# Projection start-up and batch overlap, finer split of the attention-value products, and the first batch's masks moved to another engine

A Trainium2 kernel in raw Bass, reviewed for correctness before it was run.

## The reference

~~~python
import numpy as np
import jax
import jax.numpy as jnp
def _softmax(x, axis=-1):
    return jax.nn.softmax(x, axis=axis)
def _gelu(x):
    return jax.nn.gelu(x, approximate=True)
def _silu(x):
    return jax.nn.silu(x)
def _sigmoid(x):
    return jax.nn.sigmoid(x)
def _layernorm(x, axis=-1, eps=1e-5):
    m = jnp.mean(x, axis=axis, keepdims=True)
    v = jnp.var(x, axis=axis, keepdims=True)
    return (x - m) / jnp.sqrt(v + eps)
def _scatter_add(tgt, idx, src, axis=0):
    return tgt.at[idx].add(src)
def _segment_sum(src, seg, n):
    return jax.ops.segment_sum(src, seg, n)
kernel_name = 'mk_adj_resnorm_d1_adj_512_bc9177'
def setup_inputs(seed: int = 0):
    np.random.seed(seed)
    _w = jnp.asarray
    def _rec_inputs():
        import jax
        import jax.numpy as jnp
        _gk = jax.random.key(seed)
        x = 7.22e-05 + 1 * jax.random.normal(jax.random.fold_in(_gk, 1), (16, 1024, 512), jnp.float32)
        _w = (1.0 + jnp.arange(1024, dtype=jnp.float32)) ** -0.5
        _w = _w / _w.mean()
        _pij = jnp.clip(0.00390625 * _w[:, None] * _w[None, :], 0.0, 1.0)
        _a = jax.random.uniform(jax.random.fold_in(_gk, 2), (16, 1024, 1024)) < _pij
        adj = _a.astype(jnp.int32)
        return x, adj
    x, adj = _rec_inputs()
    def _L0_gnn_setup():
        import jax, jax.numpy as jnp
        import numpy as np
        EMBED_DIM = 512
        N_HEADS = 8
        HEAD_DIM = EMBED_DIM // N_HEADS
        NEG_INF = -1000000000.0
        key = jax.random.key(seed)
        ks = jax.random.split(key, 10)
        bs, n_agents = (64, 256)
        inputs = jax.random.normal(ks[0], (bs, n_agents, EMBED_DIM), dtype=jnp.float32)
        adj = jax.random.randint(ks[1], (bs, n_agents, n_agents), 0, 2, dtype=jnp.int32)
        s = 1.0 / np.sqrt(EMBED_DIM)
        Wq = jax.random.normal(ks[2], (EMBED_DIM, EMBED_DIM), dtype=jnp.float32) * s
        Wk = jax.random.normal(ks[3], (EMBED_DIM, EMBED_DIM), dtype=jnp.float32) * s
        Wv = jax.random.normal(ks[4], (EMBED_DIM, EMBED_DIM), dtype=jnp.float32) * s
        Wo = jax.random.normal(ks[5], (EMBED_DIM, EMBED_DIM), dtype=jnp.float32) * s
        bq = jnp.zeros((EMBED_DIM,), jnp.float32)
        bk = jnp.zeros((EMBED_DIM,), jnp.float32)
        bv = jnp.zeros((EMBED_DIM,), jnp.float32)
        bo = jnp.zeros((EMBED_DIM,), jnp.float32)
        return {'inputs': inputs, 'adj': adj, 'Wq': Wq, 'bq': bq, 'Wk': Wk, 'bk': bk, 'Wv': Wv, 'bv': bv, 'Wo': Wo, 'bo': bo}
    _L0_gnn_all = _L0_gnn_setup()
    _L0_gnn_in = {k: v for k, v in _L0_gnn_all.items() if k in ('Wq', 'bq', 'Wk', 'bk', 'Wv', 'bv', 'Wo', 'bo', )}
    del _L0_gnn_all
    return {
        "x": x,
        "adj": adj,
        "L0_gnn_Wq": _L0_gnn_in["Wq"],
        "L0_gnn_bq": _L0_gnn_in["bq"],
        "L0_gnn_Wk": _L0_gnn_in["Wk"],
        "L0_gnn_bk": _L0_gnn_in["bk"],
        "L0_gnn_Wv": _L0_gnn_in["Wv"],
        "L0_gnn_bv": _L0_gnn_in["bv"],
        "L0_gnn_Wo": _L0_gnn_in["Wo"],
        "L0_gnn_bo": _L0_gnn_in["bo"],
    }
def reference(x, adj, L0_gnn_Wq, L0_gnn_bq, L0_gnn_Wk, L0_gnn_bk, L0_gnn_Wv, L0_gnn_bv, L0_gnn_Wo, L0_gnn_bo):
    import jax
    import jax.numpy as jnp
    def _L0_gnn_ref(inputs, adj, Wq, bq, Wk, bk, Wv, bv, Wo, bo):
        import jax, jax.numpy as jnp
        import numpy as np
        EMBED_DIM = 512
        N_HEADS = 8
        HEAD_DIM = EMBED_DIM // N_HEADS
        NEG_INF = -1000000000.0
        bs, n, _ = inputs.shape
        q = (inputs @ Wq + bq).reshape(bs, n, N_HEADS, HEAD_DIM)
        k = (inputs @ Wk + bk).reshape(bs, n, N_HEADS, HEAD_DIM)
        v = (inputs @ Wv + bv).reshape(bs, n, N_HEADS, HEAD_DIM)
        logits = jnp.einsum('bqhd,bkhd->bhqk', q, k) / np.sqrt(HEAD_DIM)
        mask = (adj > 0)[:, None, :, :]
        logits = jnp.where(mask, logits, NEG_INF)
        attn = jax.nn.softmax(logits, axis=-1)
        out = jnp.einsum('bhqk,bkhd->bqhd', attn, v).reshape(bs, n, EMBED_DIM)
        out = out @ Wo + bo
        return jax.nn.relu(out)
    x = _layernorm(x + _L0_gnn_ref(x, adj, L0_gnn_Wq, L0_gnn_bq, L0_gnn_Wk, L0_gnn_bk, L0_gnn_Wv, L0_gnn_bv, L0_gnn_Wo, L0_gnn_bo), axis=-1)
    return x
_drawn_inputs = setup_inputs
def setup_inputs(seed=0):
    import zlib
    import numpy as np
    out = dict(_drawn_inputs(seed))
    spreads = {'L0_gnn_bq': (0.0, 0.348),
     'L0_gnn_bk': (0.0, 0.8),
     'L0_gnn_bv': (0.0, 0.1),
     'L0_gnn_bo': (0.0, 0.1)}
    factors = {}
    for name, (base, spread) in spreads.items():
        noise = np.random.default_rng([zlib.crc32(name.encode()), seed]).standard_normal(out[name].shape)
        drawn = base * np.exp(spread * noise) if base else spread * noise
        out[name] = jnp.asarray(drawn.astype(out[name].dtype))
    for name, factor in factors.items():
        out[name] = (out[name] * factor).astype(out[name].dtype)
    return out
~~~

## The kernel before

This version passed the check below.

~~~python
import concourse.bass as bass
from concourse import mybir
from contextlib import ExitStack
F32 = mybir.dt.float32
F32R = mybir.dt.float32r
BF16 = mybir.dt.bfloat16
I32 = mybir.dt.int32
ALU = mybir.AluOpType
ACT = mybir.ActivationFunctionType
P = 128
BATCH, N, D = 16, 1024, 512
HEADS = 8
HD = D // HEADS
PAIRS = HEADS // 2
KD = D // P
QT = N // P
HALF = 512
SCALE = HD ** -0.5
MASKED = -1e30
LN_EPS = 1e-5
def project(nc, x, wq, bq, wk, bk, wv, bv, qk_parts, v_all):
    XT_ITEMS, QK_ITEMS, V_ITEMS = QT, 2 * PAIRS * 2, QT
    ITEMS = XT_ITEMS + QK_ITEMS + V_ITEMS
    SPLITS = XT_ITEMS + QK_ITEMS
    BANKS = 8
    with ExitStack() as ctx:
        def sb(name, shape, dt):
            return ctx.enter_context(nc.sbuf_tensor(name, shape, dt))
        def sem(name):
            return ctx.enter_context(nc.semaphore(name))
        w_raw = sb("w_raw", [P, 3, KD, D], F32)
        w_hi = sb("w_hi", [P, 3, KD, D], F32R)
        w_lo = sb("w_lo", [P, 3, KD, D], F32R)
        bias_qk = sb("bias_qk", [P, 2, PAIRS], F32)
        bias_v = sb("bias_v", [P, D], F32)
        ident = sb("ident", [P, P], F32)
        x_in = sb("x_in", [P, QT, D], F32)
        xt_hi = sb("xt_hi", [P, KD, N], F32R)
        xt_lo = sb("xt_lo", [P, KD, N], F32R)
        out_hi = sb("out_hi", [P, 2, N], F32R)
        out_lo = sb("out_lo", [P, 2, N], F32R)
        out_v = sb("out_v", [P, 2, D], F32)
        bank = [ctx.enter_context(nc.psum_tensor(f"bank{n}", [P, HALF], F32)) for n in range(BANKS)]
        w_in = sem("w_in")
        w_hi_done = sem("w_hi_done")
        w_lo_done = sem("w_lo_done")
        ident_zero = sem("ident_zero")
        ident_done = sem("ident_done")
        x_loaded = sem("x_loaded")
        filled = sem("filled")
        hi_done = sem("hi_done")
        emptied = sem("emptied")
        qk_free = [sem(f"qk_free{n}") for n in range(2)]
        v_free = [sem(f"v_free{n}") for n in range(2)]
        block = ctx.enter_context(nc.Block())
        @block.gpsimd
        def _(pool):
            nc.gpsimd.memset(ident[:, :], 0.0).then_inc(ident_zero, 1)
            pool.wait_ge(ident_zero, 1)
            nc.gpsimd.affine_select(out=ident[:, :], in_=ident[:, :], compare_op=ALU.not_equal, fill=1.0,
                                    base=0, pattern=[[-1, P]], channel_multiplier=1).then_inc(ident_done, 1)
            pool.dma_start(x_in[:, :, :], x[0, :, :].rearrange("(t p) d -> p t d", p=P)).then_inc(x_loaded, 16)
            with pool.Fori(1, BATCH) as b:
                pool.wait_ge(filled, b * ITEMS - (ITEMS - XT_ITEMS))
                pool.dma_start(x_in[:, :, :],
                               x[bass.ds(b, 1), :, :].rearrange("o (t p) d -> p (o t) d", p=P)).then_inc(x_loaded, 16)
        @block.sync
        def _(sp):
            for n, w in enumerate((wq, wk, wv)):
                sp.dma_start(w_raw[:, n, :, :], w.rearrange("(k p) n -> p k n", p=P)).then_inc(w_in, 16)
            with nc.allow_non_contiguous_dma(reason="512 bias values, once"):
                for n, v in enumerate((bq, bk)):
                    sp.dma_start(bias_qk[:, n, :], v.rearrange("(g p) -> p g", p=P)).then_inc(w_in, 16)
            sp.dma_start(bias_v[:, :], bv.rearrange("(a n) -> a n", a=1).to_broadcast([P, D])).then_inc(w_in, 16)
            with sp.Fori(0, BATCH) as b:
                for g in range(2 * PAIRS):
                    which, pair = g // PAIRS, g % PAIRS
                    sp.wait_ge(emptied, b * ITEMS + (XT_ITEMS + 2 * g + 2))
                    for part, src in enumerate((out_hi, out_lo)):
                        sp.dma_start(qk_parts[bass.ds(b, 1), 2 * which + part, pair * P:(pair + 1) * P, :]
                                     .rearrange("o p n -> p (o n)").bitcast(F32),
                                     src[:, g % 2, :].bitcast(F32)).then_inc(qk_free[g % 2], 16)
                for t in range(V_ITEMS):
                    sp.wait_ge(emptied, b * ITEMS + (SPLITS + t + 1))
                    sp.dma_start(v_all[bass.ds(b, 1), t * P:(t + 1) * P, :].rearrange("o p n -> p (o n)"),
                                 out_v[:, t % 2, :]).then_inc(v_free[t % 2], 16)
            for n in range(2):
                sp.wait_ge(qk_free[n], 32 + BATCH * PAIRS * 32)
                sp.wait_ge(v_free[n], 16 + BATCH * V_ITEMS // 2 * 16)
        @block.tensor
        def _(pe):
            pe.wait_ge(ident_done, 1)
            pe.wait_ge(w_hi_done, 3)
            pe.wait_ge(w_lo_done, 3)
            def product(out, parts):
                terms = [(a, b, k) for a, b in ((0, 0), (0, 1), (1, 0)) for k in range(KD)]
                for n, (a, b, k) in enumerate(terms):
                    lhs, rhs = parts(a, b, k)
                    last = nc.tensor.matmul(out, lhs, rhs, start=n == 0, stop=n == len(terms) - 1)
                last.then_inc(filled, 1)
            xt, w = (xt_hi, xt_lo), (w_hi, w_lo)
            with pe.Fori(0, BATCH) as b:
                pe.wait_ge(x_loaded, b * 16 + 16)
                for t in range(XT_ITEMS):
                    for k in range(KD):
                        last = nc.tensor.transpose(bank[t][:, k * P:(k + 1) * P], x_in[:, t, k * P:(k + 1) * P],
                                                   ident[:, :])
                    last.then_inc(filled, 1)
                for n in range(QK_ITEMS):
                    item = XT_ITEMS + n
                    which, pair, half = n // (2 * PAIRS), n // 2 % PAIRS, n % 2
                    pe.wait_ge(emptied, b * ITEMS + max(item - BANKS + 1, (half + 1) * XT_ITEMS // 2))
                    product(bank[item % BANKS][:, :],
                            lambda i, j, k: (w[i][:, which, k, pair * P:(pair + 1) * P],
                                             xt[j][:, k, half * HALF:(half + 1) * HALF]))
                for t in range(V_ITEMS):
                    item = SPLITS + t
                    pe.wait_ge(emptied, b * ITEMS + (item - BANKS + 1))
                    product(bank[item % BANKS][:, :],
                            lambda i, j, k: (xt[i][:, k, t * P:(t + 1) * P], w[j][:, 2, k, :]))
                pe.wait_ge(emptied, b * ITEMS + ITEMS)
                pe.nop(nofuse=True)
        @block.scalar
        def _(act):
            for n in range(3):
                act.wait_ge(w_in, 6 * 16)
                nc.scalar.activation(w_hi[:, n, :, :], w_raw[:, n, :, :], ACT.Copy).then_inc(w_hi_done, 1)
            for n in range(2):
                act.nop().then_inc(qk_free[n], 32)
            with act.Fori(0, BATCH) as b:
                for t in range(XT_ITEMS):
                    act.wait_ge(filled, b * ITEMS + (t + 1))
                    nc.scalar.activation(xt_hi[:, :, t * P:(t + 1) * P],
                                         bank[t][:, :].rearrange("p (k n) -> p k n", k=KD),
                                         ACT.Copy).then_inc(hi_done, 1)
                for n in range(QK_ITEMS):
                    item = XT_ITEMS + n
                    g, half = n // 2, n % 2
                    which, pair = g // PAIRS, g % PAIRS
                    if half == 0:
                        act.wait_ge(qk_free[g % 2], b * (PAIRS * 32) + (g // 2 + 1) * 32)
                    act.wait_ge(filled, b * ITEMS + (item + 1))
                    nc.scalar.activation(out_hi[:, g % 2, half * HALF:(half + 1) * HALF], bank[item % BANKS][:, :],
                                         ACT.Identity, bias=bias_qk[:, which, pair:pair + 1]).then_inc(hi_done, 1)
        @block.vector
        def _(dve):
            dve.wait_ge(w_in, 6 * 16)
            for n in range(3):
                dve.wait_ge(w_hi_done, n + 1)
                nc.vector.tensor_tensor(w_lo[:, n, :, :], w_raw[:, n, :, :], w_hi[:, n, :, :].bitcast(F32),
                                        ALU.subtract).then_inc(w_lo_done, 1)
            for n in range(2):
                dve.nop().then_inc(v_free[n], 16)
            with dve.Fori(0, BATCH) as b:
                for t in range(XT_ITEMS):
                    dve.wait_ge(hi_done, b * SPLITS + (t + 1))
                    nc.vector.tensor_tensor(xt_lo[:, :, t * P:(t + 1) * P],
                                            bank[t][:, :].rearrange("p (k n) -> p k n", k=KD),
                                            xt_hi[:, :, t * P:(t + 1) * P].bitcast(F32),
                                            ALU.subtract).then_inc(emptied, 1)
                for n in range(QK_ITEMS):
                    item = XT_ITEMS + n
                    g, half = n // 2, n % 2
                    which, pair = g // PAIRS, g % PAIRS
                    cols = slice(half * HALF, (half + 1) * HALF)
                    dve.wait_ge(hi_done, b * SPLITS + (item + 1))
                    nc.vector.scalar_tensor_tensor(out=out_lo[:, g % 2, cols], in0=bank[item % BANKS][:, :],
                                                   scalar=bias_qk[:, which, pair:pair + 1],
                                                   in1=out_hi[:, g % 2, cols].bitcast(F32),
                                                   op0=ALU.add, op1=ALU.subtract).then_inc(emptied, 1)
                for t in range(V_ITEMS):
                    item = SPLITS + t
                    dve.wait_ge(v_free[t % 2], b * (V_ITEMS // 2 * 16) + (t // 2 + 1) * 16)
                    dve.wait_ge(filled, b * ITEMS + (item + 1))
                    nc.vector.tensor_tensor(out_v[:, t % 2, :], bank[item % BANKS][:, :], bias_v[:, :],
                                            ALU.add).then_inc(emptied, 1)
def attend(nc, x, adj, wo, bo, qk_parts, v_all, out):
    ROUND = 2
    ROUNDS = BATCH // ROUND
    FIRST, LAST = 0, ROUNDS - 1
    BT = HEADS * QT
    TILES = ROUND * BT
    UNIT = 4
    UNITS = TILES // UNIT
    BU = BT // UNIT
    ALL_HEADS = ROUND * HEADS
    ALL_PAIRS = ROUND * PAIRS
    MASKS = ROUND * QT
    OUTS = ROUND * QT
    AHEAD = 3
    PARTS = 2
    MIXED = UNIT - UNIT // PARTS + 1
    TAIL = 16
    CH = UNIT // 2 * P
    RING = 4
    def out_slot(o):
        return (o // QT + 1) * BT + 11 * (o % QT) // 8
    def mask_slot(n):
        return (n // QT - 1) * BT + 4 + 4 * (n % QT)
    def outs_of(r, t, shift=0):
        return [o for o in range(-OUTS if r is not FIRST else 0, OUTS)
                if out_slot(o) + shift == t]
    def masks_of(r, t, shift=0):
        return [n for n in range(QT, MASKS + QT if r is not LAST else MASKS) if mask_slot(n) + shift == t]
    def until(engine, sem, r, per, count):
        if not isinstance(r, int):
            engine.wait_ge(sem, r * per + count)
        elif r * per + count > 0:
            engine.wait_ge(sem, r * per + count)
    def rounds(engine, slot):
        for t in range(-AHEAD, TILES):
            slot(FIRST, t)
        with engine.Fori(1, LAST) as r:
            for t in range(TILES):
                slot(r, t)
        for t in range(TILES + TAIL):
            slot(LAST, t)
    def there(r, n, per):
        return not (r is FIRST and n < 0) and not (r is LAST and n >= per)
    with ExitStack() as ctx:
        def sb(name, shape, dt):
            return ctx.enter_context(nc.sbuf_tensor(name, shape, dt))
        def pb(name, shape, dt):
            return ctx.enter_context(nc.psum_tensor(name, shape, dt))
        def sem(name):
            return ctx.enter_context(nc.semaphore(name))
        wo_hi = sb("wo_hi", [P, 2, PAIRS, D], F32R)
        wo_lo = sb("wo_lo", [P, 2, PAIRS, D], F32R)
        bias_o = sb("bias_o", [P, D], F32)
        ident = sb("ident2", [P, P], F32)
        q_stack = sb("q_stack", [P, 2, N], F32R)
        k_hi = sb("k_hi", [P, 2, N], F32R)
        k_lo = sb("k_lo", [P, 2, N], F32R)
        v_pair = sb("v_pair", [P, 2, QT, P], F32)
        adj_in = sb("adj_in", [P, 2, N], I32)
        mask = sb("mask", [P, ROUND, QT, N], BF16)
        prob = sb("prob", [P, RING, N], F32)
        wo_raw = prob[:, 0:2, :].rearrange("p a (g n) -> p (a g) n", g=2)
        neg_max = sb("neg_max", [P, RING], F32)
        row_sum = sb("row_sum", [P, RING], F32)
        row_inv = sb("row_inv", [P, RING], F32)
        prob_t = sb("prob_t", [P, 2, QT, 2, CH], F32)
        att_hi = sb("att_hi", [P, PAIRS, 2, 2, CH], F32R)
        att_lo = sb("att_lo", [P, PAIRS, 2, 2, CH], F32R)
        x_res = sb("x_res", [P, RING, D], F32)
        y = sb("y", [P, D], F32)
        z = sb("z", [P, RING, D], F32)
        stats = sb("stats", [P, 6], F32)
        mean_var = sb("mean_var", [P, RING, 2], F32)
        half_power = sb("half_power", [P, 1], F32)
        var_eps = sb("var_eps", [P, 1], F32)
        neg_mean = sb("neg_mean", [P, 1], F32)
        inv_std = sb("inv_std", [P, 1], F32)
        score = [pb(f"score{n}", [P, N], F32) for n in range(2)]
        turned = [pb(f"turned{n}", [P, HALF], F32) for n in range(2)]
        mixed = pb("mixed", [P, HALF], F32)
        outp = pb("outp", [P, HALF], F32)
        wo_in = sem("wo_in")
        wo_hi_done = sem("wo_hi_done")
        wo_lo_done = sem("wo_lo_done")
        ident_zero = sem("ident2_zero")
        ident_done = sem("ident2_done")
        head_in = [sem(f"head_in{n}") for n in range(2)]
        v_in = [sem(f"v_in{n}") for n in range(2)]
        adj_in_done = [sem(f"adj_in_done{n}") for n in range(2)]
        x_in = [sem(f"x_in{n}") for n in range(RING)]
        edges_made = sem("edges_made")
        masks_made = sem("masks_made")
        scored = sem("scored")
        masked = sem("masked")
        exped = sem("exped")
        inverted = sem("inverted")
        normed = sem("normed")
        transposed = sem("transposed")
        kept = [sem("kept_low"), sem("kept_high")]
        mixed_done = sem("mixed_done")
        att_hi_done = sem("att_hi_done")
        att_done = sem("att_done")
        projected = sem("projected")
        biased = sem("biased")
        summed = sem("summed")
        stat_done = sem("stat_done")
        ready = sem("ready")
        var_done = sem("var_done")
        std_done = sem("std_done")
        finished = sem("finished")
        z_free = [sem(f"z_free{n}") for n in range(RING)]
        block = ctx.enter_context(nc.Block())
        def batch_rows(t, r, n):
            b = r * ROUND + n // QT
            where = slice(b, b + 1) if isinstance(b, int) else bass.ds(b, 1)
            q = n % QT
            return t[where, q * P:(q + 1) * P, :].rearrange("o p n -> p (o n)")
        @block.sync
        def _(sp):
            for n in range(2):
                if n:
                    sp.wait_ge(wo_lo_done, n)
                for h in range(2):
                    sp.dma_start(wo_raw[h * HD:(h + 1) * HD, :, :],
                                 wo.rearrange("(g two p) n -> two p g n", two=2, p=HD)[(h + n) % 2, :, :, :]
                                 ).then_inc(wo_in, 16)
            sp.dma_start(bias_o[:, :], bo.rearrange("(a n) -> a n", a=1).to_broadcast([P, D])).then_inc(wo_in, 16)
            def load_head(r, h):
                until(sp, scored, r, TILES, (h - 1) * QT)
                sp.nop(nofuse=True)
                b, rows = r * ROUND + h // HEADS, slice(h % HEADS * HD, (h % HEADS + 1) * HD)
                where = slice(b, b + 1) if isinstance(b, int) else bass.ds(b, 1)
                for dst, parts in ((q_stack, (0, 1)), (k_hi, (2, 2)), (k_lo, (3, 3))):
                    for n, part in enumerate(parts):
                        sp.dma_start(dst[n * HD:(n + 1) * HD, h % 2, :].bitcast(F32),
                                     qk_parts[where, part, rows, :].rearrange("o p n -> p (o n)").bitcast(F32)
                                     ).then_inc(head_in[h % 2], 16)
            def load_v(r, pair):
                until(sp, mixed_done, r, UNITS, (pair - 1) * 4)
                sp.nop(nofuse=True)
                b, cols = r * ROUND + pair // PAIRS, slice(pair % PAIRS * P, (pair % PAIRS + 1) * P)
                where = slice(b, b + 1) if isinstance(b, int) else bass.ds(b, 1)
                sp.dma_start(v_pair[:, pair % 2, :, :],
                             v_all[where, :, cols].rearrange("o (t p) d -> p (o t) d", p=P)
                             ).then_inc(v_in[pair % 2], 16)
            def load_adj(r, n):
                until(sp, masks_made, r, MASKS, n - 1)
                sp.nop(nofuse=True)
                sp.dma_start(adj_in[:, n % 2, :], batch_rows(adj, r, n)).then_inc(adj_in_done[n % 2], 16)
            def load_x(r, o):
                until(sp, summed, r, OUTS, o - (RING - 1))
                sp.nop(nofuse=True)
                sp.dma_start(x_res[:, o % RING, :], batch_rows(x, r, o)).then_inc(x_in[o % RING], 16)
            def store(r, o):
                until(sp, finished, r, OUTS, o + 1)
                sp.nop(nofuse=True)
                sp.dma_start(batch_rows(out, r, o), z[:, o % RING, :]).then_inc(z_free[o % RING], 16)
            load_adj(FIRST, 0)
            load_head(FIRST, 0)
            for n in range(1, QT):
                load_adj(FIRST, n)
            load_v(FIRST, 0)
            def slot(r, t):
                h, pair = (t + AHEAD) // QT + 1, (t - UNIT) // (2 * QT) + 1
                if (t + AHEAD) % QT == 0 and there(r, h, ALL_HEADS):
                    load_head(r, h)
                if (t - UNIT) % (2 * QT) == 0 and there(r, pair, ALL_PAIRS):
                    load_v(r, pair)
                for n in masks_of(r, t, -3):
                    load_adj(r, n)
                for o in outs_of(r, t, -3):
                    load_x(r, o)
                for o in outs_of(r, t, 3):
                    store(r, o)
            rounds(sp, slot)
            for n in range(RING):
                sp.wait_ge(z_free[n], 16 + ROUNDS * OUTS // RING * 16)
        @block.gpsimd
        def _(pool):
            nc.gpsimd.memset(ident[:, :], 0.0).then_inc(ident_zero, 1)
            pool.wait_ge(ident_zero, 1)
            nc.gpsimd.affine_select(out=ident[:, :], in_=ident[:, :], compare_op=ALU.not_equal, fill=1.0,
                                    base=0, pattern=[[-1, P]], channel_multiplier=1).then_inc(ident_done, 1)
            nc.gpsimd.memset(half_power[:, :], -0.5).then_inc(ident_done, 1)
            def make_mask(r, n):
                until(pool, adj_in_done[n % 2], r, MASKS // 2 * 16, (n // 2 + 1) * 16)
                until(pool, masked, r, TILES, (n // QT - 1) * BT)
                pool.nop(nofuse=True)
                where = mask[:, n // QT % 2, n % QT, :]
                nc.gpsimd.tensor_scalar(where, adj_in[:, n % 2, :], 1.0, 0.0, ALU.min, ALU.max).then_inc(edges_made, 1)
                until(pool, edges_made, r, MASKS, n + 1)
                pool.nop(nofuse=True)
                nc.gpsimd.tensor_scalar(where, where, -MASKED, MASKED, ALU.mult, ALU.add).then_inc(masks_made, 1)
            def normalise(r, t):
                until(pool, inverted, r, TILES, t + 1)
                pool.nop(nofuse=True)
                nc.gpsimd.tensor_scalar(prob[:, t % RING, :], prob[:, t % RING, :],
                                        row_inv[:, t % RING:t % RING + 1], 1.0,
                                        ALU.mult, ALU.mult).then_inc(normed, 1)
            def finish(r, o):
                until(pool, ready, r, OUTS, o + 1)
                until(pool, finished, r, OUTS, o)
                pool.nop(nofuse=True)
                nc.gpsimd.tensor_scalar(var_eps[:, :], mean_var[:, o % RING, 1:2], LN_EPS, None,
                                        ALU.add).then_inc(var_done, 1)
                nc.gpsimd.tensor_scalar(neg_mean[:, :], mean_var[:, o % RING, 0:1], -1.0, None,
                                        ALU.mult).then_inc(var_done, 1)
                until(pool, var_done, r, 2 * OUTS, 2 * (o + 1))
                nc.gpsimd.tensor_tensor(inv_std[:, :], var_eps[:, :], half_power[:, :], ALU.pow).then_inc(std_done, 1)
                until(pool, std_done, r, OUTS, o + 1)
                pool.nop(nofuse=True)
                nc.gpsimd.tensor_scalar(z[:, o % RING, :], z[:, o % RING, :], neg_mean[:, :], inv_std[:, :],
                                        ALU.add, ALU.mult).then_inc(finished, 1)
            pool.wait_ge(ident_done, 2)
            for n in range(4):
                make_mask(FIRST, n)
            def slot(r, t):
                for o in outs_of(r, t, 1):
                    finish(r, o)
                if there(r, t + AHEAD - 1, TILES):
                    normalise(r, t + AHEAD - 1)
                if r is FIRST and 4 <= t + AHEAD + 3 < QT:
                    make_mask(r, t + AHEAD + 3)
                for n in masks_of(r, t):
                    make_mask(r, n)
            rounds(pool, slot)
        @block.tensor
        def _(pe):
            pe.wait_ge(ident_done, 2)
            pe.wait_ge(wo_lo_done, 2)
            def scores(r, t):
                h, q = t // QT, t % QT
                buf = h % 2
                if q == 0:
                    until(pe, head_in[buf], r, ALL_HEADS // 2 * 96, (h // 2 + 1) * 96)
                until(pe, masked, r, TILES, t - 1)
                for n, k in enumerate((k_hi, k_lo)):
                    for half in range(2):
                        cols = slice(half * HALF, (half + 1) * HALF)
                        last = nc.tensor.matmul(score[t % 2][:, cols], q_stack[:, buf, q * P:(q + 1) * P],
                                                k[:, buf, cols], start=n == 0, stop=n == 1)
                last.then_inc(scored, 1)
            def turn(r, t):
                until(pe, normed, r, TILES, t + 1)
                for half in range(2):
                    until(pe, kept[half], r, TILES, t)
                    for n in range(4):
                        k = half * 4 + n
                        last = nc.tensor.transpose(turned[half][:, n * P:(n + 1) * P],
                                                   prob[:, t % RING, k * P:(k + 1) * P], ident[:, :])
                    last.then_inc(transposed, 1)
            def mix(r, u, part):
                h = u * UNIT // QT
                pair = h // 2
                if part == 0:
                    if u % 4 == 0:
                        until(pe, v_in[pair % 2], r, ALL_PAIRS // 2 * 16, (pair // 2 + 1) * 16)
                    for half in range(2):
                        until(pe, kept[half], r, TILES, (u + 1) * UNIT)
                    until(pe, att_done, r, UNITS, u)
                for k in range(part * QT // PARTS, (part + 1) * QT // PARTS):
                    for n in range(2):
                        chunk = n if h % 2 == 0 else 1 - n
                        last = nc.tensor.matmul(mixed[n * HD:(n + 1) * HD, 0:CH],
                                                v_pair[:, pair % 2, k, h % 2 * HD:(h % 2 + 1) * HD],
                                                prob_t[:, u % 2, k, chunk, :], start=k == 0, stop=k == QT - 1)
                if part == PARTS - 1:
                    last.then_inc(mixed_done, 1)
            def project_out(r, o):
                q = o % QT
                of_head, chunk, off = q // 4, q % 4 // 2, q % 2 * P
                until(pe, att_done, r, UNITS, (o // QT + 1) * BU - 1 + of_head)
                until(pe, biased, r, OUTS, o)
                att, w = (att_hi, att_lo), (wo_hi, wo_lo)
                terms = [(a, c, g) for a, c in ((0, 0), (0, 1), (1, 0)) for g in range(PAIRS)]
                for n, (a, c, g) in enumerate(terms):
                    last = nc.tensor.matmul(outp[:, :], att[a][:, g, of_head, chunk, off:off + P],
                                            w[c][:, chunk, g, :], start=n == 0, stop=n == len(terms) - 1)
                last.then_inc(projected, 1)
            def slot(r, t):
                u = t // UNIT - 1
                if there(r, t + AHEAD, TILES):
                    scores(r, t + AHEAD)
                if t >= 0 and there(r, t, TILES):
                    turn(r, t)
                if t % (UNIT // PARTS) == 0 and there(r, u, UNITS):
                    mix(r, u, t % UNIT * PARTS // UNIT)
                for o in outs_of(r, t):
                    project_out(r, o)
            rounds(pe, slot)
        def turned_out(half, t):
            in_unit = t % UNIT
            off = in_unit % 2 * P
            return prob_t[:, t // UNIT % 2, half * 4:half * 4 + 4, in_unit // 2, off:off + P]
        def att_part(att, u, n):
            h = u * UNIT // QT
            chunk = n if h % 2 == 0 else 1 - n
            return att[n * HD:(n + 1) * HD, h % HEADS // 2, u % 2, chunk, :]
        @block.scalar
        def _(act):
            for n in range(2):
                act.wait_ge(wo_in, 32 if n == 0 else 80)
                nc.scalar.activation(wo_hi[:, n, :, :], wo_raw[:, :, :], ACT.Copy).then_inc(wo_hi_done, 1)
            def exponential(r, t):
                until(act, masked, r, TILES, t + 1)
                nc.scalar.activation(prob[:, t % RING, :], prob[:, t % RING, :], ACT.Exp,
                                     bias=neg_max[:, t % RING:t % RING + 1], scale=-1.0,
                                     accum_out=row_sum[:, t % RING:t % RING + 1]).then_inc(exped, 1)
            def keep_low(r, t):
                until(act, transposed, r, 2 * TILES, 2 * t + 1)
                if t % UNIT == 0:
                    until(act, mixed_done, r, UNITS, t // UNIT - 1)
                nc.scalar.activation(turned_out(0, t), turned[0][:, :].rearrange("p (k n) -> p k n", k=4),
                                     ACT.Copy).then_inc(kept[0], 1)
            def att_high(r, u):
                until(act, mixed_done, r, UNITS, u + 1)
                if u % BU < 2:
                    until(act, projected, r, OUTS, (u // BU - 1) * QT + (u % 2 + 1) * 4)
                for n in range(2):
                    nc.scalar.activation(att_part(att_hi, u, n), mixed[n * HD:(n + 1) * HD, 0:CH],
                                         ACT.Copy).then_inc(att_hi_done, 1)
            def slot(r, t):
                u = (t - 1) // UNIT - 1
                if t % UNIT == MIXED and there(r, u, UNITS):
                    att_high(r, u)
                if there(r, t + AHEAD - 1, TILES):
                    exponential(r, t + AHEAD - 1)
                if t >= 0 and there(r, t, TILES):
                    keep_low(r, t)
            rounds(act, slot)
        @block.vector
        def _(dve):
            for n in range(2):
                dve.wait_ge(wo_in, 32 if n == 0 else 80)
                dve.wait_ge(wo_hi_done, n + 1)
                nc.vector.tensor_tensor(wo_lo[:, n, :, :], wo_raw[:, :, :], wo_hi[:, n, :, :].bitcast(F32),
                                        ALU.subtract).then_inc(wo_lo_done, 1)
            def mask_and_max(r, t):
                j, q = t // BT, t % QT
                if t % BT < QT:
                    until(dve, masks_made, r, MASKS, j * QT + q + 1)
                until(dve, scored, r, TILES, t + 1)
                until(dve, transposed, r, 2 * TILES, 2 * (t - (RING - 1)))
                dve.nop(nofuse=True)
                nc.vector.tensor_tensor_reduce(out=prob[:, t % RING, :], in0=score[t % 2][:, :],
                                               in1=mask[:, j % 2, q, :], scale=-SCALE, scalar=3e38,
                                               op0=ALU.add, op1=ALU.min,
                                               accum_out=neg_max[:, t % RING:t % RING + 1]).then_inc(masked, 1)
            def invert(r, t):
                until(dve, exped, r, TILES, t + 1)
                nc.vector.reciprocal(row_inv[:, t % RING:t % RING + 1],
                                     row_sum[:, t % RING:t % RING + 1]).then_inc(inverted, 1)
            def keep_high(r, t):
                until(dve, transposed, r, 2 * TILES, 2 * t + 2)
                if t % UNIT == 0:
                    until(dve, mixed_done, r, UNITS, t // UNIT - 1)
                nc.vector.tensor_copy(turned_out(1, t), turned[1][:, :].rearrange("p (k n) -> p k n", k=4)
                                      ).then_inc(kept[1], 1)
            def att_low(r, u):
                until(dve, att_hi_done, r, 2 * UNITS, 2 * (u + 1))
                for n in range(2):
                    last = nc.vector.tensor_tensor(att_part(att_lo, u, n), mixed[n * HD:(n + 1) * HD, 0:CH],
                                                   att_part(att_hi, u, n).bitcast(F32), ALU.subtract)
                last.then_inc(att_done, 1)
            def add_norm(r, o):
                until(dve, projected, r, OUTS, o + 1)
                nc.vector.tensor_tensor(y[:, :], outp[:, :], bias_o[:, :], ALU.add).then_inc(biased, 1)
                until(dve, biased, r, OUTS, o + 1)
                until(dve, x_in[o % RING], r, OUTS // RING * 16, (o // RING + 1) * 16)
                until(dve, z_free[o % RING], r, OUTS // RING * 16, (o // RING + 1) * 16)
                nc.vector.scalar_tensor_tensor(out=z[:, o % RING, :], in0=y[:, :], scalar=0.0,
                                               in1=x_res[:, o % RING, :],
                                               op0=ALU.max, op1=ALU.add).then_inc(summed, 1)
                until(dve, summed, r, OUTS, o + 1)
                nc.vector.bn_stats(out=stats[:, :], in_=z[:, o % RING, :]).then_inc(stat_done, 1)
                until(dve, stat_done, r, OUTS, o + 1)
                dve.nop(nofuse=True)
                nc.vector.bn_aggr(out=mean_var[:, o % RING, :], in_=stats[:, :]).then_inc(ready, 1)
            for n in range(RING):
                dve.nop().then_inc(z_free[n], 16)
            def slot(r, t):
                u = (t - 1) // UNIT - 1
                if t % UNIT == MIXED and there(r, u, UNITS):
                    att_low(r, u)
                if there(r, t + AHEAD, TILES):
                    mask_and_max(r, t + AHEAD)
                if there(r, t + AHEAD - 1, TILES):
                    invert(r, t + AHEAD - 1)
                if t >= 0 and there(r, t, TILES):
                    keep_high(r, t)
                for o in outs_of(r, t):
                    add_norm(r, o)
            rounds(dve, slot)
def build(nc, x, adj, wq, bq, wk, bk, wv, bv, wo, bo, out):
    qk_parts = nc.dram_tensor("qk_parts", (BATCH, 4, D, N), F32R, kind="Internal").ap()
    v_all = nc.dram_tensor("v_all", (BATCH, N, D), F32, kind="Internal").ap()
    project(nc, x, wq, bq, wk, bk, wv, bv, qk_parts, v_all)
    attend(nc, x, adj, wo, bo, qk_parts, v_all, out)
_INS = ['x', 'adj', 'L0_gnn_Wq', 'L0_gnn_bq', 'L0_gnn_Wk', 'L0_gnn_bk', 'L0_gnn_Wv', 'L0_gnn_bv', 'L0_gnn_Wo',
        'L0_gnn_bo']
def kernel(**inputs):
    import numpy as _np
    import concourse.bacc as _bacc
    from concourse import mybir as _mybir
    from concourse.bass_utils import run_bass_kernel_spmd as _run
    nc = _bacc.Bacc("TRN2", target_bir_lowering=False, num_devices=1)
    arrays, args = {}, []
    for name in _INS:
        a = _np.ascontiguousarray(inputs[name])
        arrays[f"in_{name}_dram"] = a
        args.append(nc.dram_tensor(f"in_{name}_dram", a.shape, _mybir.dt.from_np(a.dtype), kind="ExternalInput").ap())
    out = nc.dram_tensor("out_0_dram", (BATCH, N, D), _mybir.dt.float32, kind="ExternalOutput").ap()
    build(nc, *args, out)
    r = _run(nc, [arrays], core_ids=[0])
    return r.results[0]["out_0_dram"]
~~~

## The change

The change removes stalls. In `project` the three weights get their own load semaphores, their splitting is interleaved with the first batch, and PE may start the next batch's transposes bank by bank instead of draining at the end of each batch. In `attend` each unit's value product is spread over four slots instead of two, and its evacuation moves one slot later. The eight masks of the very first batch are made on the Vector engine by a single compare-and-multiply just before use, so GpSimd starts with normalisation.

~~~diff
--- before.py
+++ after.py
@@ -17,8 +17,13 @@
 HALF = 512
 SCALE = HD ** -0.5
 MASKED = -1e30
 LN_EPS = 1e-5
+def until(engine, sem, r, per, count):
+    if not isinstance(r, int):
+        engine.wait_ge(sem, r * per + count)
+    elif r * per + count > 0:
+        engine.wait_ge(sem, r * per + count)
 def project(nc, x, wq, bq, wk, bk, wv, bv, qk_parts, v_all):
     XT_ITEMS, QK_ITEMS, V_ITEMS = QT, 2 * PAIRS * 2, QT
     ITEMS = XT_ITEMS + QK_ITEMS + V_ITEMS
     SPLITS = XT_ITEMS + QK_ITEMS
@@ -40,9 +45,10 @@
         out_hi = sb("out_hi", [P, 2, N], F32R)
         out_lo = sb("out_lo", [P, 2, N], F32R)
         out_v = sb("out_v", [P, 2, D], F32)
         bank = [ctx.enter_context(nc.psum_tensor(f"bank{n}", [P, HALF], F32)) for n in range(BANKS)]
-        w_in = sem("w_in")
+        w_in = [sem(f"w_in{n}") for n in range(3)]
+        bias_in = sem("bias_in")
         w_hi_done = sem("w_hi_done")
         w_lo_done = sem("w_lo_done")
         ident_zero = sem("ident_zero")
         ident_done = sem("ident_done")
@@ -66,13 +72,13 @@
                                x[bass.ds(b, 1), :, :].rearrange("o (t p) d -> p (o t) d", p=P)).then_inc(x_loaded, 16)
         @block.sync
         def _(sp):
             for n, w in enumerate((wq, wk, wv)):
-                sp.dma_start(w_raw[:, n, :, :], w.rearrange("(k p) n -> p k n", p=P)).then_inc(w_in, 16)
+                sp.dma_start(w_raw[:, n, :, :], w.rearrange("(k p) n -> p k n", p=P)).then_inc(w_in[n], 16)
             with nc.allow_non_contiguous_dma(reason="512 bias values, once"):
                 for n, v in enumerate((bq, bk)):
-                    sp.dma_start(bias_qk[:, n, :], v.rearrange("(g p) -> p g", p=P)).then_inc(w_in, 16)
-            sp.dma_start(bias_v[:, :], bv.rearrange("(a n) -> a n", a=1).to_broadcast([P, D])).then_inc(w_in, 16)
+                    sp.dma_start(bias_qk[:, n, :], v.rearrange("(g p) -> p g", p=P)).then_inc(bias_in, 16)
+            sp.dma_start(bias_v[:, :], bv.rearrange("(a n) -> a n", a=1).to_broadcast([P, D])).then_inc(bias_in, 16)
             with sp.Fori(0, BATCH) as b:
                 for g in range(2 * PAIRS):
                     which, pair = g // PAIRS, g % PAIRS
                     sp.wait_ge(emptied, b * ITEMS + (XT_ITEMS + 2 * g + 2))
@@ -89,92 +95,110 @@
                 sp.wait_ge(v_free[n], 16 + BATCH * V_ITEMS // 2 * 16)
         @block.tensor
         def _(pe):
             pe.wait_ge(ident_done, 1)
-            pe.wait_ge(w_hi_done, 3)
-            pe.wait_ge(w_lo_done, 3)
             def product(out, parts):
                 terms = [(a, b, k) for a, b in ((0, 0), (0, 1), (1, 0)) for k in range(KD)]
                 for n, (a, b, k) in enumerate(terms):
                     lhs, rhs = parts(a, b, k)
                     last = nc.tensor.matmul(out, lhs, rhs, start=n == 0, stop=n == len(terms) - 1)
                 last.then_inc(filled, 1)
             xt, w = (xt_hi, xt_lo), (w_hi, w_lo)
-            with pe.Fori(0, BATCH) as b:
-                pe.wait_ge(x_loaded, b * 16 + 16)
+            def batch(b):
+                until(pe, x_loaded, b, 16, 16)
                 for t in range(XT_ITEMS):
+                    until(pe, emptied, b, ITEMS, t - BANKS + 1)
                     for k in range(KD):
                         last = nc.tensor.transpose(bank[t][:, k * P:(k + 1) * P], x_in[:, t, k * P:(k + 1) * P],
                                                    ident[:, :])
                     last.then_inc(filled, 1)
                 for n in range(QK_ITEMS):
                     item = XT_ITEMS + n
                     which, pair, half = n // (2 * PAIRS), n // 2 % PAIRS, n % 2
-                    pe.wait_ge(emptied, b * ITEMS + max(item - BANKS + 1, (half + 1) * XT_ITEMS // 2))
+                    if n % (2 * PAIRS) == 0:
+                        pe.wait_ge(w_lo_done, which + 1)
+                    until(pe, emptied, b, ITEMS, max(item - BANKS + 1, (half + 1) * XT_ITEMS // 2))
                     product(bank[item % BANKS][:, :],
                             lambda i, j, k: (w[i][:, which, k, pair * P:(pair + 1) * P],
                                              xt[j][:, k, half * HALF:(half + 1) * HALF]))
+                pe.wait_ge(w_lo_done, 3)
                 for t in range(V_ITEMS):
                     item = SPLITS + t
-                    pe.wait_ge(emptied, b * ITEMS + (item - BANKS + 1))
+                    until(pe, emptied, b, ITEMS, item - BANKS + 1)
                     product(bank[item % BANKS][:, :],
                             lambda i, j, k: (xt[i][:, k, t * P:(t + 1) * P], w[j][:, 2, k, :]))
-                pe.wait_ge(emptied, b * ITEMS + ITEMS)
-                pe.nop(nofuse=True)
+            batch(0)
+            with pe.Fori(1, BATCH) as b:
+                batch(b)
         @block.scalar
         def _(act):
-            for n in range(3):
-                act.wait_ge(w_in, 6 * 16)
-                nc.scalar.activation(w_hi[:, n, :, :], w_raw[:, n, :, :], ACT.Copy).then_inc(w_hi_done, 1)
             for n in range(2):
                 act.nop().then_inc(qk_free[n], 32)
-            with act.Fori(0, BATCH) as b:
+            def split_weight(n):
+                act.wait_ge(w_in[n], 16)
+                nc.scalar.activation(w_hi[:, n, :, :], w_raw[:, n, :, :], ACT.Copy).then_inc(w_hi_done, 1)
+            def batch(b):
                 for t in range(XT_ITEMS):
-                    act.wait_ge(filled, b * ITEMS + (t + 1))
+                    until(act, filled, b, ITEMS, t + 1)
                     nc.scalar.activation(xt_hi[:, :, t * P:(t + 1) * P],
                                          bank[t][:, :].rearrange("p (k n) -> p k n", k=KD),
                                          ACT.Copy).then_inc(hi_done, 1)
+                if isinstance(b, int):
+                    split_weight(1)
+                    split_weight(2)
+                    act.wait_ge(bias_in, 48)
                 for n in range(QK_ITEMS):
                     item = XT_ITEMS + n
                     g, half = n // 2, n % 2
                     which, pair = g // PAIRS, g % PAIRS
                     if half == 0:
-                        act.wait_ge(qk_free[g % 2], b * (PAIRS * 32) + (g // 2 + 1) * 32)
-                    act.wait_ge(filled, b * ITEMS + (item + 1))
+                        until(act, qk_free[g % 2], b, PAIRS * 32, (g // 2 + 1) * 32)
+                    until(act, filled, b, ITEMS, item + 1)
                     nc.scalar.activation(out_hi[:, g % 2, half * HALF:(half + 1) * HALF], bank[item % BANKS][:, :],
                                          ACT.Identity, bias=bias_qk[:, which, pair:pair + 1]).then_inc(hi_done, 1)
+            split_weight(0)
+            batch(0)
+            with act.Fori(1, BATCH) as b:
+                batch(b)
         @block.vector
         def _(dve):
-            dve.wait_ge(w_in, 6 * 16)
-            for n in range(3):
+            for n in range(2):
+                dve.nop().then_inc(v_free[n], 16)
+            def split_weight(n):
                 dve.wait_ge(w_hi_done, n + 1)
                 nc.vector.tensor_tensor(w_lo[:, n, :, :], w_raw[:, n, :, :], w_hi[:, n, :, :].bitcast(F32),
                                         ALU.subtract).then_inc(w_lo_done, 1)
-            for n in range(2):
-                dve.nop().then_inc(v_free[n], 16)
-            with dve.Fori(0, BATCH) as b:
+            def batch(b):
                 for t in range(XT_ITEMS):
-                    dve.wait_ge(hi_done, b * SPLITS + (t + 1))
+                    until(dve, hi_done, b, SPLITS, t + 1)
                     nc.vector.tensor_tensor(xt_lo[:, :, t * P:(t + 1) * P],
                                             bank[t][:, :].rearrange("p (k n) -> p k n", k=KD),
                                             xt_hi[:, :, t * P:(t + 1) * P].bitcast(F32),
                                             ALU.subtract).then_inc(emptied, 1)
+                if isinstance(b, int):
+                    split_weight(1)
+                    split_weight(2)
+                    dve.wait_ge(bias_in, 48)
                 for n in range(QK_ITEMS):
                     item = XT_ITEMS + n
                     g, half = n // 2, n % 2
                     which, pair = g // PAIRS, g % PAIRS
                     cols = slice(half * HALF, (half + 1) * HALF)
-                    dve.wait_ge(hi_done, b * SPLITS + (item + 1))
+                    until(dve, hi_done, b, SPLITS, item + 1)
                     nc.vector.scalar_tensor_tensor(out=out_lo[:, g % 2, cols], in0=bank[item % BANKS][:, :],
                                                    scalar=bias_qk[:, which, pair:pair + 1],
                                                    in1=out_hi[:, g % 2, cols].bitcast(F32),
                                                    op0=ALU.add, op1=ALU.subtract).then_inc(emptied, 1)
                 for t in range(V_ITEMS):
                     item = SPLITS + t
-                    dve.wait_ge(v_free[t % 2], b * (V_ITEMS // 2 * 16) + (t // 2 + 1) * 16)
-                    dve.wait_ge(filled, b * ITEMS + (item + 1))
+                    until(dve, v_free[t % 2], b, V_ITEMS // 2 * 16, (t // 2 + 1) * 16)
+                    until(dve, filled, b, ITEMS, item + 1)
                     nc.vector.tensor_tensor(out_v[:, t % 2, :], bank[item % BANKS][:, :], bias_v[:, :],
                                             ALU.add).then_inc(emptied, 1)
+            split_weight(0)
+            batch(0)
+            with dve.Fori(1, BATCH) as b:
+                batch(b)
 def attend(nc, x, adj, wo, bo, qk_parts, v_all, out):
     ROUND = 2
     ROUNDS = BATCH // ROUND
     FIRST, LAST = 0, ROUNDS - 1
@@ -187,10 +211,8 @@
     ALL_PAIRS = ROUND * PAIRS
     MASKS = ROUND * QT
     OUTS = ROUND * QT
     AHEAD = 3
-    PARTS = 2
-    MIXED = UNIT - UNIT // PARTS + 1
     TAIL = 16
     CH = UNIT // 2 * P
     RING = 4
     def out_slot(o):
@@ -201,13 +223,8 @@
         return [o for o in range(-OUTS if r is not FIRST else 0, OUTS)
                 if out_slot(o) + shift == t]
     def masks_of(r, t, shift=0):
         return [n for n in range(QT, MASKS + QT if r is not LAST else MASKS) if mask_slot(n) + shift == t]
-    def until(engine, sem, r, per, count):
-        if not isinstance(r, int):
-            engine.wait_ge(sem, r * per + count)
-        elif r * per + count > 0:
-            engine.wait_ge(sem, r * per + count)
     def rounds(engine, slot):
         for t in range(-AHEAD, TILES):
             slot(FIRST, t)
         with engine.Fori(1, LAST) as r:
@@ -363,9 +380,9 @@
                 until(pool, masked, r, TILES, (n // QT - 1) * BT)
                 pool.nop(nofuse=True)
                 where = mask[:, n // QT % 2, n % QT, :]
                 nc.gpsimd.tensor_scalar(where, adj_in[:, n % 2, :], 1.0, 0.0, ALU.min, ALU.max).then_inc(edges_made, 1)
-                until(pool, edges_made, r, MASKS, n + 1)
+                until(pool, edges_made, r, MASKS, n + 1 - QT)
                 pool.nop(nofuse=True)
                 nc.gpsimd.tensor_scalar(where, where, -MASKED, MASKED, ALU.mult, ALU.add).then_inc(masks_made, 1)
             def normalise(r, t):
                 until(pool, inverted, r, TILES, t + 1)
@@ -387,17 +404,13 @@
                 pool.nop(nofuse=True)
                 nc.gpsimd.tensor_scalar(z[:, o % RING, :], z[:, o % RING, :], neg_mean[:, :], inv_std[:, :],
                                         ALU.add, ALU.mult).then_inc(finished, 1)
             pool.wait_ge(ident_done, 2)
-            for n in range(4):
-                make_mask(FIRST, n)
             def slot(r, t):
                 for o in outs_of(r, t, 1):
                     finish(r, o)
                 if there(r, t + AHEAD - 1, TILES):
                     normalise(r, t + AHEAD - 1)
-                if r is FIRST and 4 <= t + AHEAD + 3 < QT:
-                    make_mask(r, t + AHEAD + 3)
                 for n in masks_of(r, t):
                     make_mask(r, n)
             rounds(pool, slot)
         @block.tensor
@@ -433,15 +446,15 @@
                         until(pe, v_in[pair % 2], r, ALL_PAIRS // 2 * 16, (pair // 2 + 1) * 16)
                     for half in range(2):
                         until(pe, kept[half], r, TILES, (u + 1) * UNIT)
                     until(pe, att_done, r, UNITS, u)
-                for k in range(part * QT // PARTS, (part + 1) * QT // PARTS):
+                for k in (2 * part, 2 * part + 1):
                     for n in range(2):
                         chunk = n if h % 2 == 0 else 1 - n
                         last = nc.tensor.matmul(mixed[n * HD:(n + 1) * HD, 0:CH],
                                                 v_pair[:, pair % 2, k, h % 2 * HD:(h % 2 + 1) * HD],
                                                 prob_t[:, u % 2, k, chunk, :], start=k == 0, stop=k == QT - 1)
-                if part == PARTS - 1:
+                if part == UNIT - 1:
                     last.then_inc(mixed_done, 1)
             def project_out(r, o):
                 q = o % QT
                 of_head, chunk, off = q // 4, q % 4 // 2, q % 2 * P
@@ -453,15 +466,17 @@
                     last = nc.tensor.matmul(outp[:, :], att[a][:, g, of_head, chunk, off:off + P],
                                             w[c][:, chunk, g, :], start=n == 0, stop=n == len(terms) - 1)
                 last.then_inc(projected, 1)
             def slot(r, t):
-                u = t // UNIT - 1
+                u, part = t // UNIT - 1, t % UNIT
                 if there(r, t + AHEAD, TILES):
                     scores(r, t + AHEAD)
+                if part > 0 and there(r, u, UNITS):
+                    mix(r, u, part)
                 if t >= 0 and there(r, t, TILES):
                     turn(r, t)
-                if t % (UNIT // PARTS) == 0 and there(r, u, UNITS):
-                    mix(r, u, t % UNIT * PARTS // UNIT)
+                if part == 0 and there(r, u, UNITS):
+                    mix(r, u, part)
                 for o in outs_of(r, t):
                     project_out(r, o)
             rounds(pe, slot)
         def turned_out(half, t):
@@ -495,10 +510,10 @@
                 for n in range(2):
                     nc.scalar.activation(att_part(att_hi, u, n), mixed[n * HD:(n + 1) * HD, 0:CH],
                                          ACT.Copy).then_inc(att_hi_done, 1)
             def slot(r, t):
-                u = (t - 1) // UNIT - 1
-                if t % UNIT == MIXED and there(r, u, UNITS):
+                u = t // UNIT - 2
+                if t % UNIT == 0 and there(r, u, UNITS):
                     att_high(r, u)
                 if there(r, t + AHEAD - 1, TILES):
                     exponential(r, t + AHEAD - 1)
                 if t >= 0 and there(r, t, TILES):
@@ -510,10 +525,16 @@
                 dve.wait_ge(wo_in, 32 if n == 0 else 80)
                 dve.wait_ge(wo_hi_done, n + 1)
                 nc.vector.tensor_tensor(wo_lo[:, n, :, :], wo_raw[:, :, :], wo_hi[:, n, :, :].bitcast(F32),
                                         ALU.subtract).then_inc(wo_lo_done, 1)
+            def first_mask(n):
+                dve.wait_ge(adj_in_done[n % 2], (n // 2 + 1) * 16)
+                nc.vector.tensor_scalar(mask[:, 0, n, :], adj_in[:, n % 2, :], 0.0, MASKED,
+                                        ALU.is_le, ALU.mult).then_inc(masks_made, 1)
             def mask_and_max(r, t):
                 j, q = t // BT, t % QT
+                if r is FIRST and t < QT:
+                    first_mask(t)
                 if t % BT < QT:
                     until(dve, masks_made, r, MASKS, j * QT + q + 1)
                 until(dve, scored, r, TILES, t + 1)
                 until(dve, transposed, r, 2 * TILES, 2 * (t - (RING - 1)))
@@ -554,10 +575,10 @@
                 nc.vector.bn_aggr(out=mean_var[:, o % RING, :], in_=stats[:, :]).then_inc(ready, 1)
             for n in range(RING):
                 dve.nop().then_inc(z_free[n], 16)
             def slot(r, t):
-                u = (t - 1) // UNIT - 1
-                if t % UNIT == MIXED and there(r, u, UNITS):
+                u = t // UNIT - 2
+                if t % UNIT == 0 and there(r, u, UNITS):
                     att_low(r, u)
                 if there(r, t + AHEAD, TILES):
                     mask_and_max(r, t + AHEAD)
                 if there(r, t + AHEAD - 1, TILES):
~~~

## The check

The check is the build for the chip, then a run in the instruction-level simulator with its race detector on. The run must end, and the outputs must be finite and agree with the reference within bounds. The ways it can end:

A. it passes
B. a data race: two accesses to the same memory (SBUF, PSUM or DRAM) that nothing orders, a PSUM bank conflict among them
C. a semaphore race: a wait that different increments can meet, or an increment or clear that is not ordered with a wait and can change what the wait sees
D. deadlock or hang: instructions wait on each other for ever, whether the build finds the cycle, the simulator stops, or the run times out
E. NaN or inf turns up in an output or on the way
F. wrong values: finite, but they differ from the reference by more than the check allows
G. a read of memory that was never written or still holds another tile's data, or an access out of bounds
H. the build refuses the kernel: no space, an operand or instruction that the hardware rules do not allow, or a check of the builder such as low-precision accumulation
I. the chip stops the program with an error

## The review, before the run

**Project, banks across batches.** The end-of-batch drain is replaced by `until(pe, emptied, b, ITEMS, t - BANKS + 1)`. ITEMS is 32, so bank t was last used by V item 24+t. That item raises `emptied` to 32(b-1)+25+t = 32b+t-7, exactly the awaited value. For b=0 all counts are at most 0 and are skipped, which is right for fresh banks. DVE is the only incrementer and reads each split bank after ACT (`hi_done`), so ACT's reads are covered.

**xt_hi / xt_lo across batches.** ACT rewrites `xt_hi` after `filled` reaches 32b+t+1, which includes every V product of the previous batch. DVE rewrites `xt_lo` after `hi_done`, so it is ordered behind that. `x_in` is still reloaded at 32(b-1)+8, after all eight transposes.

**Weights.** DVE no longer waits for the load itself. `w_hi_done >= n+1` follows ACT's `w_in[n]` wait, so the order is transitive. PE needs `w_lo_done` 1, 2 and 3 before Q, K and V.
- DVE does split 0 before the batch and splits 1 and 2 before its first QK item. PE reaches n=8 needing only `emptied >= 8`, so no cycle forms.
- `bias_in` totals 3×16 = 48, and both consumers wait for all of it.
- The `qk_free` and `v_free` seeds still precede every DMA increment.

**Mix in four parts.** k runs over 2·part and 2·part+1, covering 0..7 in the old order, with start at k=0 and stop at k=7. Unit u occupies slots 4u+4..4u+7.
- Evacuation at `u = t // UNIT - 2` is slot 4u+8. Part 0 of unit u+1 is in that same slot and waits `att_done >= u+1`.
- ACT and DVE run that evacuation first in their slot and need only PE's slot 4u+7. There is no deadlock, and `mixed` is not overwritten early.
- `prob_t` is refilled by tile 4u+8 after `mixed_done >= u+1`. `v_pair` reuse still counts whole units.

**Output projection.** For batch j, rows q 0..3 need unit 16j+14, evacuated at slot 64(j+1), the slot of the first `project_out`. Rows q 4..7 need unit 16j+15, evacuated at 64(j+1)+4, and start at +5.
- Reuse of `att`: unit 16j is evacuated at 64j+8 after four projections, the last at 64j+4. Unit 16j+1 is evacuated at 64j+12, after the eighth at 64j+9.
- Round edges: round r starts with u=-2 at t=0, the first round ends with u=29, and the last reaches u=31 at t=132, inside the tail.

**Masks: the place of least trust.** `masks_made` now has two incrementing engines, eight increments from DVE and then GpSimd from n=8.
- GpSimd's mask 8 is in slot 4, after `normalise(6)`, which waits `inverted >= 7`.
- DVE issues `invert(6)` after `mask_and_max(7)`, which has itself waited `masks_made >= 8`. The ninth increment is therefore ordered behind the eighth, and no wait can be met by the wrong one.
- `edges_made` lost its first eight increments, and `n + 1 - QT` gives 1 for n=8 and 16r+1 in later rounds.

**Adjacency loads.** SP's preamble blocks at `load_adj(7)` until six masks exist, which is DVE slot 2. Reaching it needs only head 0 and adjacency 0..5. `load_v(0)` is needed at PE slot 4 and head 1 at PE slot 5, both after that point. `load_adj(8)` waits for seven masks, DVE slot 3, with head 1 already issued. `adj_in` is overwritten only after mask n-2 has counted.

**Mask buffer and values.** DVE waits for its own mask's increment before reading it. GpSimd rewrites half 0 only after `masked >= 64`. `is_le` then `mult` gives -1e30 or -0.0, equivalent to the old 0. A fully masked row still becomes uniform, as in the reference. Operand kinds match the old GpSimd call: int32 in, bf16 out, fp32 immediates.

**Leftovers.** No use of `PARTS` or `MIXED` remains. `until` at module level has the same body. SBUF and PSUM sizes are unchanged.

Chances: A 87%, B 4%, C 3%, D 3%, E 0.5%, F 1%, G 0.5%, H 0.8%, I 0.2%.

Forecast: A

## The result

The version passed the check.

## Why

The version before the change passed and this version passed. No run with a single part left out is shown, so the reasons below come from the code. None of the slips named was run.

**Masks made by two engines.** `masks_made` gets its first eight increments from DVE (`first_mask`) and the rest from GpSimd.
- GpSimd's first mask is n=8, in slot `mask_slot(8)` = 4. It comes after `normalise(r, t + AHEAD - 1)`, that is `normalise(6)`, which waits for `inverted` 7.
- In DVE's program `invert(6)` follows `mask_and_max(7)`, which has waited for `masks_made` 8. The ninth increment therefore always comes after the eighth.
- Had GpSimd begun mask 8 without that link, a count of 8 could have been met while mask 7 was missing.
- DVE also waits for its own increment before `tensor_tensor_reduce` reads the mask. The Trainium skill's page "VectorE: DVE Perf Modes" says program order on that engine does not make a read-after-write safe.

**`edges_made`.** It has lost eight increments, and the wait became `n + 1 - QT`. For n=8 that asks for 1. Each round before the last adds 16, so round r begins at 16r+1. The old `n + 1` would have asked for 9 with one increment made, and GpSimd would have stopped.

**Adjacency loads.** SP's preamble holds `load_adj(7)` until six masks exist. The sixth is made in DVE slot 2, and reaching it needs head 0 and the first six adjacency tiles, all issued earlier. PE first needs `load_v(0)` in slot 4 and head 1 in slot 5.

**Banks across batches.** Bank t is last used by V item 24+t of the previous batch. Emptying it brings `emptied` to 32(b-1)+25+t = 32b+t-7, which is the new wait `t - BANKS + 1`. One less would let a transpose overwrite a bank DVE is still reading. `xt_hi` is rewritten only after the new batch's transpose has counted in `filled`, behind every V product of the old batch.

**Weight loads.** Each weight has its own `w_in[n]`, awaited at its full 16, and `bias_in` is awaited at its full 48. One shared semaphore awaited at 16, 32 and 48 would let one load's partial increments stand in for another's. PE waits for `w_lo_done` 1, 2 and 3 before Q, K and V. DVE makes splits 1 and 2 before its first QK item, so no cycle forms.

**The four-part mix.** Unit u fills `mixed` in slots 4u+4 to 4u+7, with `start=k == 0` and `stop=k == QT - 1`. Scores, transposes and projections between the parts use other banks, so their starts do not disturb the open sums.
- Evacuation is in slot 4u+8. Part 0 of unit u+1 is in that same slot and waits for `att_done` u+1.
- ACT and DVE evacuate first in their slot, and what they wait for from PE lies in earlier PE slots. With evacuation placed after `keep_low` and `keep_high` the counts would still close, with less slack.
- Row 4 of a batch is projected at 64(j+1)+5, one slot after the last unit is evacuated.
- The last round reaches u=31 at t=132, inside `TAIL`.

**Numbers.** `ALU.is_le, ALU.mult` gives -1e30 or -0.0, which acts as the old 0 when added.

The pass does not show whether any stall shrank, nor how close the outputs came to the bounds.

## On a chip

A simulator pass leaves the speed gain open, and also whether the real engines never meet in one PSUM bank and quadrant once the stages overlap more. By the code every such pair is ordered by a semaphore, and the skill's PSUM page says a collision raises an error on hardware. Nothing shown ran on a chip.

## The review in hindsight

The forecast was right. The deciding step was naming the two-engine `masks_made` as the place of least trust and tracing it to a real order: mask 8 behind `normalise(6)`, `inverted >= 7`, `invert(6)` after `mask_and_max(7)`, and that behind `masks_made >= 8`. Nothing in `make_mask` states this order; it comes from the slot numbers.

The bank count 32b+t-7 and the check of `n + 1 - QT` were worked with numbers, and both agree with the code. The sentence that evacuation needs "only PE's slot 4u+7" does not name the `projected` wait for the first two units of a batch, but it holds: those projections lie in PE slots before 4u+7, and the review closes that wait under output projection. The review does not say that the open accumulation in `mixed` spans other matmuls in other banks, as it already did with two parts; this is safe, and a line on it would have completed the mix section.

## What to carry to other kernels

When part of a semaphore's increments moves to another engine, find the chain that orders the last increment of one engine before the first of the other, and recount every semaphore whose increments were removed. When an end-of-loop drain is replaced by per-bank waits, compute the last user of each bank in the previous trip and compare its count with the new wait. When one wait for several loads in flight together is split into stages, give each stage its own semaphore and await it at its full count, because the skill's DMA page says partial increments of loads in flight on one semaphore can add up to a false completion.
